# Completion tracking of the embedding gathers: per-chunk semaphores replaced by rotating lane semaphores, on the issuing queue and in the transposes that consume the rows

A Trainium2 kernel in raw Bass, reviewed for correctness before it was run.

## The reference

~~~python
import numpy as np
import jax
import jax.numpy as jnp
def _softmax(x, axis=-1):
    return jax.nn.softmax(x, axis=axis)
def _gelu(x):
    return jax.nn.gelu(x, approximate=True)
def _silu(x):
    return jax.nn.silu(x)
def _sigmoid(x):
    return jax.nn.sigmoid(x)
def _layernorm(x, axis=-1, eps=1e-05):
    m = jnp.mean(x, axis=axis, keepdims=True)
    v = jnp.var(x, axis=axis, keepdims=True)
    return (x - m) / jnp.sqrt(v + eps)
def _scatter_add(tgt, idx, src, axis=0):
    return tgt.at[idx].add(src)
def _segment_sum(src, seg, n):
    return jax.ops.segment_sum(src, seg, n)
kernel_name = 'mk_rec_standalone_d1_rec_r8_900268'
def setup_inputs(seed: int=0):
    np.random.seed(seed)
    _w = jnp.asarray
    def _rec_inputs():
        import jax
        import jax.numpy as jnp
        _rk = jax.random.key(seed)
        r_price = 0.00386106 + 1.00199 * jax.random.normal(jax.random.fold_in(_rk, 1), (2048,), jnp.float32)
        r_x_cat = jnp.stack([jax.random.randint(jax.random.fold_in(jax.random.fold_in(_rk, 2), 0), (2048,), 17, 99964, jnp.int32), jax.random.randint(jax.random.fold_in(jax.random.fold_in(_rk, 2), 1), (2048,), 3, 99987, jnp.int32), jax.random.randint(jax.random.fold_in(jax.random.fold_in(_rk, 2), 2), (2048,), 1, 99978, jnp.int32), jax.random.randint(jax.random.fold_in(jax.random.fold_in(_rk, 2), 3), (2048,), 11, 99990, jnp.int32), jax.random.randint(jax.random.fold_in(jax.random.fold_in(_rk, 2), 4), (2048,), 10, 99996, jnp.int32), jax.random.randint(jax.random.fold_in(jax.random.fold_in(_rk, 2), 5), (2048,), 7, 99998, jnp.int32), jax.random.randint(jax.random.fold_in(jax.random.fold_in(_rk, 2), 6), (2048,), 5, 99990, jnp.int32), jax.random.randint(jax.random.fold_in(jax.random.fold_in(_rk, 2), 7), (2048,), 4, 99996, jnp.int32), jax.random.randint(jax.random.fold_in(jax.random.fold_in(_rk, 2), 8), (2048,), 6, 99995, jnp.int32), jax.random.randint(jax.random.fold_in(jax.random.fold_in(_rk, 2), 9), (2048,), 2, 99998, jnp.int32), jax.random.randint(jax.random.fold_in(jax.random.fold_in(_rk, 2), 10), (2048,), 0, 99993, jnp.int32), jax.random.randint(jax.random.fold_in(jax.random.fold_in(_rk, 2), 11), (2048,), 1, 12500, jnp.int32), jax.random.randint(jax.random.fold_in(jax.random.fold_in(_rk, 2), 12), (2048,), 18, 12500, jnp.int32), jax.random.randint(jax.random.fold_in(jax.random.fold_in(_rk, 2), 13), (2048,), 1, 99995, jnp.int32), jax.random.randint(jax.random.fold_in(jax.random.fold_in(_rk, 2), 14), (2048,), 0, 99998, jnp.int32), jax.random.randint(jax.random.fold_in(jax.random.fold_in(_rk, 2), 15), (2048,), 4, 99999, jnp.int32), jax.random.randint(jax.random.fold_in(jax.random.fold_in(_rk, 2), 16), (2048,), 6, 12498, jnp.int32), jax.random.randint(jax.random.fold_in(jax.random.fold_in(_rk, 2), 17), (2048,), 0, 99997, jnp.int32), jax.random.randint(jax.random.fold_in(jax.random.fold_in(_rk, 2), 18), (2048,), 16, 99994, jnp.int32), jax.random.randint(jax.random.fold_in(jax.random.fold_in(_rk, 2), 19), (2048,), 9, 99997, jnp.int32), jax.random.randint(jax.random.fold_in(jax.random.fold_in(_rk, 2), 20), (2048,), 0, 99981, jnp.int32), jax.random.randint(jax.random.fold_in(jax.random.fold_in(_rk, 2), 21), (2048,), 8, 99999, jnp.int32), jax.random.randint(jax.random.fold_in(jax.random.fold_in(_rk, 2), 22), (2048,), 0, 99988, jnp.int32), jax.random.randint(jax.random.fold_in(jax.random.fold_in(_rk, 2), 23), (2048,), 0, 99993, jnp.int32), jax.random.randint(jax.random.fold_in(jax.random.fold_in(_rk, 2), 24), (2048,), 2, 12499, jnp.int32), jax.random.randint(jax.random.fold_in(jax.random.fold_in(_rk, 2), 25), (2048,), 5, 99988, jnp.int32)], axis=0)
        return (r_price, r_x_cat)
    r_price, r_x_cat = _rec_inputs()
    def _L0_rec_setup():
        import jax, jax.numpy as jnp
        import numpy as np
        NUM_FIELDS = 26
        VOCAB = 12500
        B = 2048
        D = 64
        BM1, BM2 = (128, 64)
        TM1, TM2 = (256, 1)
        NUM_FEATS = NUM_FIELDS + 1
        NUM_INTER = NUM_FEATS * (NUM_FEATS - 1) // 2
        TOP_IN = NUM_INTER + BM2
        _IU, _JU = np.triu_indices(NUM_FEATS, k=1)
        key = jax.random.key(seed)
        ks = jax.random.split(key, 13)
        x_cat = jax.random.randint(ks[0], (NUM_FIELDS, B), 0, VOCAB)
        price = jax.random.normal(ks[1], (B,), dtype=jnp.float32)
        emb_tables = jax.random.normal(ks[2], (NUM_FIELDS, VOCAB, D), dtype=jnp.float32) * 0.05
        Wp = jax.random.normal(ks[3], (1, D), dtype=jnp.float32) * 0.1
        bp = jnp.zeros((D,), jnp.float32)
        W1 = jax.random.normal(ks[4], (D, BM1), dtype=jnp.float32) * 0.1
        b1 = jnp.zeros((BM1,), jnp.float32)
        W2 = jax.random.normal(ks[5], (BM1, BM2), dtype=jnp.float32) * 0.1
        b2 = jnp.zeros((BM2,), jnp.float32)
        Wt1 = jax.random.normal(ks[6], (TOP_IN, TM1), dtype=jnp.float32) * 0.05
        bt1 = jnp.zeros((TM1,), jnp.float32)
        Wt2 = jax.random.normal(ks[7], (TM1, TM2), dtype=jnp.float32) * 0.05
        bt2 = jnp.zeros((TM2,), jnp.float32)
        return {'x_cat': x_cat, 'price': price, 'emb_tables': emb_tables, 'Wp': Wp, 'bp': bp, 'W1': W1, 'b1': b1, 'W2': W2, 'b2': b2, 'Wt1': Wt1, 'bt1': bt1, 'Wt2': Wt2, 'bt2': bt2}
    _L0_rec_all = _L0_rec_setup()
    _L0_rec_in = {k: v for k, v in _L0_rec_all.items() if k in ('emb_tables', 'Wp', 'bp', 'W1', 'b1', 'W2', 'b2', 'Wt1', 'bt1', 'Wt2', 'bt2')}
    del _L0_rec_all
    return {'r_price': r_price, 'r_x_cat': r_x_cat, 'L0_rec_emb_tables': _L0_rec_in['emb_tables'], 'L0_rec_Wp': _L0_rec_in['Wp'], 'L0_rec_bp': _L0_rec_in['bp'], 'L0_rec_W1': _L0_rec_in['W1'], 'L0_rec_b1': _L0_rec_in['b1'], 'L0_rec_W2': _L0_rec_in['W2'], 'L0_rec_b2': _L0_rec_in['b2'], 'L0_rec_Wt1': _L0_rec_in['Wt1'], 'L0_rec_bt1': _L0_rec_in['bt1'], 'L0_rec_Wt2': _L0_rec_in['Wt2'], 'L0_rec_bt2': _L0_rec_in['bt2']}
def reference(r_price, r_x_cat, L0_rec_emb_tables, L0_rec_Wp, L0_rec_bp, L0_rec_W1, L0_rec_b1, L0_rec_W2, L0_rec_b2, L0_rec_Wt1, L0_rec_bt1, L0_rec_Wt2, L0_rec_bt2):
    import jax
    import jax.numpy as jnp
    def _L0_rec_ref(x_cat, price, emb_tables, Wp, bp, W1, b1, W2, b2, Wt1, bt1, Wt2, bt2):
        import jax, jax.numpy as jnp
        import numpy as np
        NUM_FIELDS = 26
        VOCAB = 12500
        B = 2048
        D = 64
        BM1, BM2 = (128, 64)
        TM1, TM2 = (256, 1)
        NUM_FEATS = NUM_FIELDS + 1
        NUM_INTER = NUM_FEATS * (NUM_FEATS - 1) // 2
        TOP_IN = NUM_INTER + BM2
        _IU, _JU = np.triu_indices(NUM_FEATS, k=1)
        emb = emb_tables[jnp.arange(NUM_FIELDS)[:, None], x_cat]
        emb = jnp.transpose(emb, (1, 0, 2))
        dense_embed = price[:, None] @ Wp + bp
        feats = jnp.concatenate([emb, dense_embed[:, None, :]], axis=1)
        gram = jnp.einsum('bid,bjd->bij', feats, feats)
        interactions = gram[:, _IU, _JU]
        h = jax.nn.relu(dense_embed @ W1 + b1)
        dense_out = jax.nn.relu(h @ W2 + b2)
        concat = jnp.concatenate([interactions, dense_out], axis=1)
        t = jax.nn.relu(concat @ Wt1 + bt1)
        out = (t @ Wt2 + bt2)[:, 0]
        return out
    y = _L0_rec_ref(r_x_cat, r_price, L0_rec_emb_tables, L0_rec_Wp, L0_rec_bp, L0_rec_W1, L0_rec_b1, L0_rec_W2, L0_rec_b2, L0_rec_Wt1, L0_rec_bt1, L0_rec_Wt2, L0_rec_bt2)
    return y
_drawn_inputs = setup_inputs
def setup_inputs(seed=0):
    import zlib
    import numpy as np
    out = dict(_drawn_inputs(seed))
    spreads = {'L0_rec_bp': (0.0, 0.1),
     'L0_rec_b1': (0.0, 0.1),
     'L0_rec_b2': (0.0, 0.1),
     'L0_rec_bt1': (0.0, 0.1)}
    factors = {}
    for name, (base, spread) in spreads.items():
        noise = np.random.default_rng([zlib.crc32(name.encode()), seed]).standard_normal(out[name].shape)
        drawn = base * np.exp(spread * noise) if base else spread * noise
        out[name] = jnp.asarray(drawn.astype(out[name].dtype))
    for name, factor in factors.items():
        out[name] = (out[name] * factor).astype(out[name].dtype)
    return out
~~~

## The kernel before

This version passed the check below.

~~~python
from contextlib import ExitStack
import concourse.bass as bass
from concourse import mybir
FIELDS, VOCAB, BATCH, D = 26, 12500, 2048, 64
BM1, BM2, TM1 = 128, 64, 256
P = 128
TILES = BATCH // P
SLOTS = FIELDS + 1
PAD = 32
QUAD = 32
GROUP = P // QUAD
HALF = P // 2
UNITS = 2
UNIT = HALF // UNITS
GROUPS = HALF // GROUP
ROUNDS = 4
RG = GROUPS // ROUNDS
SLABS = -(-SLOTS // GROUP)
BANK = 512
CHUNKS = [(0, 8), (8, 16), (16, 24), (24, 26)]
WARM = {TILES - 2: (0, 12, 4, 1, 1), TILES - 1: (0, 7, 3, 1, 1)}
TO_GRAM, TO_TOP = 4, 5
NPAIR = SLOTS * (SLOTS - 1) // 2
ROW = FIELDS * D
WP, BP, B1, B2, BT1, WT2, BT2 = 0, 1, 2, 3, 4, 6, 8
CONSTS = 9
def rec_kernel(nc, price, x_cat, table, consts, w1, w2, wt1_pairs, wt1_dense, out):
    fp32, i32, u32 = mybir.dt.float32, mybir.dt.int32, mybir.dt.uint32
    ALU, ACT = mybir.AluOpType, mybir.ActivationFunctionType
    with ExitStack() as ctx:
        def sb(name, shape, dt=fp32):
            return ctx.enter_context(nc.sbuf_tensor(name, shape, dt))
        def pb(name, shape):
            return ctx.enter_context(nc.psum_tensor(name, shape, fp32))
        def sem(name):
            return ctx.enter_context(nc.semaphore(name))
        raw_idx = sb("raw_idx", [P, TILES * FIELDS], i32)
        field_base = sb("field_base", [P, FIELDS], i32)
        last_base = sb("last_base", [P, FIELDS], i32)
        wrap = sb("wrap", [P, TILES * FIELDS])
        wrapped = sb("wrapped", [P, TILES * FIELDS])
        clamped = sb("clamped", [P, TILES * FIELDS])
        row_idx = sb("row_idx", [P, TILES * FIELDS], u32)
        gathered = sb("gathered", [P, TILES * ROW])
        feats = sb("feats", [P, HALF, PAD])
        gram = sb("gram", [P, SLABS * P])
        ident = sb("ident", [P, P])
        price_bc = sb("price_bc", [P, BATCH])
        dense = sb("dense", [D, P])
        hidden = sb("hidden", [BM1, P])
        dense_out = sb("dense_out", [BM2, P])
        top = sb("top", [P, 2 * P])
        scores = sb("scores", [1, BATCH])
        consts_sb = sb("consts_sb", [P, CONSTS])
        w1_sb, w2_sb = sb("w1_sb", [D, BM1]), sb("w2_sb", [BM1, BM2])
        wt1p_sb, wt1d_sb = sb("wt1p_sb", [P, SLABS * TM1]), sb("wt1d_sb", [BM2, TM1])
        def const(col, part=slice(0, P)):
            return consts_sb[part, col:col + 1]
        ps_gram = [pb(f"ps_gram{i}", [P, 2 * BANK]) for i in range(2)]
        ps_trans = [pb(f"ps_trans{i}", [P, BANK]) for i in range(2)]
        ps_mlp = [pb(f"ps_mlp{i}", [P, BANK]) for i in range(2)]
        ps_top = [ps_mlp[m][:, 0:P] for m in range(2)]
        ps_hidden = ps_mlp[0][:, P:2 * P]
        ps_dense_out = ps_mlp[0][0:BM2, 2 * P:3 * P]
        ps_score = ps_mlp[1][0:1, P:2 * P]
        first_idx_loaded = sem("first_idx_loaded")
        idx_loaded = sem("idx_loaded")
        base_made = sem("base_made")
        idx_step = sem("idx_step")
        rows_made = sem("rows_made")
        small_loaded = sem("small_loaded")
        price_loaded = sem("price_loaded")
        pairs_loaded = sem("pairs_loaded")
        ident_zeroed = sem("ident_zeroed")
        ident_made = sem("ident_made")
        feats_zeroed = sem("feats_zeroed")
        chunk_gathered = [sem(f"chunk_gathered{c}") for c in range(len(CHUNKS))]
        chunk_transposed = [sem(f"chunk_transposed{c}") for c in range(len(CHUNKS))]
        trans_evac_dve = sem("trans_evac_dve")
        trans_evac_act = sem("trans_evac_act")
        dense_made = sem("dense_made")
        dense_slot_set = sem("dense_slot_set")
        hidden_summed = sem("hidden_summed")
        hidden_made = sem("hidden_made")
        dense_out_summed = sem("dense_out_summed")
        dense_out_made = sem("dense_out_made")
        gram_done = sem("gram_done")
        gram_evac_dve = sem("gram_evac_dve")
        gram_evac_act = sem("gram_evac_act")
        top_summed = [sem(f"top_summed{m}") for m in range(2)]
        top_made = sem("top_made")
        score_summed = sem("score_summed")
        score_stored = sem("score_stored")
        out_written = sem("out_written")
        rows = table.rearrange("f v d -> (f v) d")
        NC = len(CHUNKS)
        gram_to = gram[:, :].rearrange("p (j h g s) -> p h g j s", j=SLABS, h=2, g=GROUPS, s=GROUP)
        gram_from = [ps[:, :].rearrange("p (h g s j c) -> p h g s j c", h=2, g=RG, s=GROUP, j=PAD // GROUP, c=GROUP)
                     for ps in ps_gram]
        def evacuate_gram(copy, r, quads):
            last = None
            for s in quads:
                for c in range(GROUP):
                    last = copy(gram_to[QUAD * c:QUAD * (c + 1), :, RG * r:RG * (r + 1), :, s],
                                gram_from[r % 2][QUAD * s:QUAD * (s + 1), :, :, s, 0:SLABS, c])
            return last
        def evacuate_chunk(copy, c, q):
            f0, f1 = CHUNKS[c]
            n = (f1 - f0) // 2
            src = ps_trans[c % 2][:, 0:n * P].rearrange("p (k h b) -> p h b k", k=n, h=2)
            for h in range(2):
                last = copy(feats[D * h:D * (h + 1), :, 1 + f0 + q:f1 + q:2], src[D * q:D * (q + 1), h, :, :])
            return last
        def evacuate_unit_chunk(copy, c, kk):
            f0, f1 = CHUNKS[c]
            src = ps_trans[c % 2][:, :].rearrange("p (m q h b) -> p m q h b", m=BANK // P, q=2, h=2)
            for u in range(UNITS):
                slots = [s for s in range(f0 + kk, f1, 2) if s // (FIELDS // 2) == u]
                if not slots:
                    continue
                m0, n, f = (slots[0] - f0) // 2, len(slots), 1 + 2 * (slots[0] % (FIELDS // 2))
                for h in range(2):
                    dst = feats[D * h:D * (h + 1), UNIT * u:UNIT * (u + 1), f:f + 4 * n]
                    dst = dst.rearrange("p b (m r) -> p m r b", r=4)[:, :, 0:2, :]
                    last = copy(dst, src[D * kk:D * (kk + 1), m0:m0 + n, :, h, :])
            return last
        block = ctx.enter_context(nc.Block())
        @block.sync
        def _(sp):
            sp.dma_start(raw_idx[:, 0:FIELDS], x_cat[:, 0:FIELDS]).then_inc(first_idx_loaded, 16)
            sp.dma_start(raw_idx[:, FIELDS:], x_cat[:, FIELDS:]).then_inc(idx_loaded, 16)
            sp.dma_start(price_bc[:, :], price.rearrange("(o b) -> o b", o=1).to_broadcast([P, BATCH])).then_inc(price_loaded, 16)
            sp.dma_start(wt1p_sb[:, :], wt1_pairs).then_inc(pairs_loaded, 16)
            sp.wait_ge(score_stored, TILES + 1)
            sp.dma_start(out.rearrange("(o b) -> o b", o=1), scores[:, :]).then_inc(out_written, 16)
            sp.wait_ge(out_written, 16)
        @block.gpsimd
        def _(pool):
            pool.iota(field_base[:, :], pattern=[[VOCAB, FIELDS]], base=0, channel_multiplier=0).then_inc(base_made, 1)
            for q in range(2):
                pool.wait_ge(base_made, q + 1)
                pool.iota(last_base[HALF * q:HALF * (q + 1), :], pattern=[[0, UNITS], [2 * VOCAB, FIELDS // 2]],
                          base=q * VOCAB, channel_multiplier=0).then_inc(base_made, 1)
            pool.wait_ge(base_made, 3)
            pool.memset(ident[:, :], 0.0).then_inc(ident_zeroed, 1)
            pool.wait_ge(ident_zeroed, 1)
            pool.affine_select(out=ident[:, :], in_=ident[:, :], compare_op=ALU.not_equal, fill=1.0,
                               base=0, pattern=[[-1, P]], channel_multiplier=1).then_inc(ident_made, 1)
            for t in range(TILES):
                if t == 0:
                    pool.wait_ge(rows_made, 1)
                else:
                    pool.wait_ge(rows_made, 3)
                for c, (f0, f1) in enumerate(CHUNKS):
                    if t > 0:
                        pool.wait_ge(chunk_gathered[c], 16 * (f1 - f0) * t)
                    for f in range(f0, f1):
                        at = t * FIELDS + f
                        pool.indirect_dma_start(out=gathered[:, at * D:(at + 1) * D], out_offset=None, in_=rows,
                                                in_offset=bass.IndirectOffsetOnAxis(ap=row_idx[:, at:at + 1], axis=0))\
                            .then_inc(chunk_gathered[c], 16)
        @block.scalar
        def _(act):
            act.dma_start(consts_sb[:, :], consts).then_inc(small_loaded, 16)
            act.dma_start(w1_sb[:, :], w1).then_inc(small_loaded, 16)
            act.dma_start(w2_sb[:, :], w2).then_inc(small_loaded, 16)
            act.dma_start(wt1d_sb[:, :], wt1_dense).then_inc(small_loaded, 16)
            act.wait_ge(small_loaded, 16 * 4)
            act.wait_ge(price_loaded, 16)
            act.wait_ge(feats_zeroed, 1)
            act.sem_inc(trans_evac_act, 2)
            act.sem_inc(gram_evac_act, 2)
            act.sem_inc(score_stored, 1)
            def dense_features(dst, part, first, n, t):
                return nc.scalar.activation(dst, price_bc[part, t * P + first:t * P + first + n], ACT.Identity,
                                            bias=const(BP, part), scale=const(WP, part))
            def odd_fields(c, t, evacuate=evacuate_chunk):
                act.wait_ge(chunk_transposed[c], t + 1)
                evacuate(nc.scalar.copy, c, 1).then_inc(trans_evac_act, 1)
            def gram_round(r, t):
                act.wait_ge(gram_done, ROUNDS * t + r + 1)
                evacuate_gram(nc.scalar.copy, r, (2, 3)).then_inc(gram_evac_act, 1)
            def dense_parts(t):
                dense_features(dense[:, :], slice(0, D), 0, P, t).then_inc(dense_made, 1)
                dense_features(feats[0:D, :, 0], slice(0, D), 0, HALF, t).then_inc(dense_slot_set, 1)
                dense_features(feats[D:P, :, 0], slice(D, P), HALF, HALF, t).then_inc(dense_slot_set, 1)
            def hidden_relu(t):
                act.wait_ge(hidden_summed, t + 1)
                nc.scalar.activation(hidden[:, :], ps_hidden, ACT.Relu, bias=const(B1)).then_inc(hidden_made, 1)
            def dense_out_relu(t):
                act.wait_ge(dense_out_summed, t + 1)
                nc.scalar.activation(dense_out[:, :], ps_dense_out, ACT.Relu, bias=const(B2, slice(0, BM2)))\
                    .then_inc(dense_out_made, 1)
            def top_relu(t):
                act.wait_ge(top_summed[0], t + 1)
                nc.scalar.activation(top[:, 0:P], ps_top[0], ACT.Relu, bias=const(BT1)).then_inc(top_made, 1)
            def store_scores(t):
                act.wait_ge(score_summed, t + 1)
                nc.scalar.activation(scores[:, t * P:(t + 1) * P], ps_score, ACT.Identity,
                                     bias=const(BT2, slice(0, 1))).then_inc(score_stored, 1)
            def tile(t, first=False, next_evacuate=evacuate_chunk):
                dense_parts(t)
                odd_fields(1, t)
                hidden_relu(t)
                odd_fields(2, t)
                dense_out_relu(t)
                odd_fields(3, t)
                if not first:
                    store_scores(t - 1)
                for r in range(ROUNDS):
                    gram_round(r, t)
                odd_fields(0, t + 1, evacuate=next_evacuate)
                top_relu(t)
            odd_fields(0, 0)
            tile(0, first=True)
            for t in range(1, TILES - 2):
                tile(t)
            tile(TILES - 2, next_evacuate=evacuate_unit_chunk)
            t = TILES - 1
            dense_parts(t)
            odd_fields(1, t, evacuate_unit_chunk)
            hidden_relu(t)
            dense_out_relu(t)
            store_scores(t - 1)
            for r in range(ROUNDS // 2):
                gram_round(r, t)
            odd_fields(2, t, evacuate_unit_chunk)
            odd_fields(3, t, evacuate_unit_chunk)
            for r in range(ROUNDS // 2, ROUNDS):
                gram_round(r, t)
            top_relu(t)
            store_scores(t)
        @block.vector
        def _(dve):
            steps = [0]
            def step(instruction):
                instruction.then_inc(idx_step, 1)
                steps[0] += 1
                dve.wait_ge(idx_step, steps[0])
            def clamp(a, b):
                step(nc.vector.tensor_scalar(wrap[:, a:b], raw_idx[:, a:b], 0.0, float(VOCAB), ALU.is_lt, ALU.mult))
                step(nc.vector.tensor_tensor(wrapped[:, a:b], wrap[:, a:b], raw_idx[:, a:b], ALU.add))
                step(nc.vector.tensor_scalar(clamped[:, a:b], wrapped[:, a:b], 0.0, float(VOCAB - 1), ALU.max, ALU.min))
            dve.wait_ge(first_idx_loaded, 16)
            clamp(0, FIELDS)
            dve.wait_ge(base_made, 3)
            nc.vector.tensor_tensor(row_idx[:, 0:FIELDS], clamped[:, 0:FIELDS], field_base[:, :], ALU.add)\
                .then_inc(rows_made, 1)
            dve.wait_ge(idx_loaded, 16)
            clamp(FIELDS, TILES * FIELDS)
            a, b, e = FIELDS, (TILES - 1) * FIELDS, TILES * FIELDS
            nc.vector.tensor_tensor(row_idx[:, a:b].rearrange("p (t f) -> p t f", f=FIELDS),
                                    clamped[:, a:b].rearrange("p (t f) -> p t f", f=FIELDS),
                                    field_base[:, :].rearrange("p (o f) -> p o f", o=1)
                                    .to_broadcast([P, TILES - 2, FIELDS]), ALU.add).then_inc(rows_made, 1)
            nc.vector.tensor_tensor(row_idx[:, b:e], clamped[:, b:e], last_base[:, :], ALU.add)\
                .then_inc(rows_made, 1)
            nc.vector.memset(feats[:, :, :], 0.0).then_inc(feats_zeroed, 1)
            dve.wait_ge(feats_zeroed, 1)
            dve.wait_ge(small_loaded, 16 * 4)
            dve.sem_inc(trans_evac_dve, 2)
            dve.sem_inc(gram_evac_dve, 2)
            def even_fields(c, t, evacuate=evacuate_chunk):
                dve.wait_ge(chunk_transposed[c], t + 1)
                evacuate(nc.vector.tensor_copy, c, 0).then_inc(trans_evac_dve, 1)
            def gram_round(r, t):
                dve.wait_ge(gram_done, ROUNDS * t + r + 1)
                evacuate_gram(nc.vector.tensor_copy, r, (0, 1)).then_inc(gram_evac_dve, 1)
            def top_relu(t):
                dve.wait_ge(top_summed[1], t + 1)
                nc.vector.tensor_scalar(top[:, P:2 * P], ps_top[1], const(BT1 + 1), 0.0, ALU.add, ALU.max)\
                    .then_inc(top_made, 1)
            def tile(t, next_evacuate=evacuate_chunk):
                for c in range(1, NC):
                    even_fields(c, t)
                for r in range(ROUNDS):
                    gram_round(r, t)
                even_fields(0, t + 1, next_evacuate)
                top_relu(t)
            even_fields(0, 0)
            for t in range(TILES - 2):
                tile(t)
            tile(TILES - 2, evacuate_unit_chunk)
            t = TILES - 1
            even_fields(1, t, evacuate_unit_chunk)
            for r in range(ROUNDS // 2):
                gram_round(r, t)
            even_fields(2, t, evacuate_unit_chunk)
            even_fields(3, t, evacuate_unit_chunk)
            for r in range(ROUNDS // 2, ROUNDS):
                gram_round(r, t)
            top_relu(t)
        @block.tensor
        def _(pe):
            pe.wait_ge(ident_made, 1)
            pe.wait_ge(small_loaded, 16 * 4)
            pe.wait_ge(pairs_loaded, 16)
            def keep_warm(t, place, bank):
                if t in WARM and place > 0:
                    for _ in range(WARM[t][place - 1]):
                        nc.tensor.matmul(ps_trans[bank][:, 0:TM1], ident[:, :], wt1p_sb[:, 0:TM1], start=True, stop=True)
            def transpose_chunk(t, c):
                f0, f1 = CHUNKS[c]
                pe.wait_ge(trans_evac_dve, NC * t + c + 1)
                pe.wait_ge(trans_evac_act, NC * t + c + 1)
                keep_warm(t, c, c % 2)
                pe.wait_ge(chunk_gathered[c], 16 * (f1 - f0) * (t + 1))
                for k in range((f1 - f0) // 2):
                    f = f0 + 2 * k
                    last = nc.tensor.transpose(ps_trans[c % 2][:, k * P:(k + 1) * P],
                                               gathered[:, t * ROW + f * D:t * ROW + (f + 2) * D], ident[:, :])
                last.then_inc(chunk_transposed[c], 1)
            def hidden_layer(t):
                pe.wait_ge(dense_made, t + 1)
                nc.tensor.matmul(ps_hidden, w1_sb[:, :], dense[:, :], start=True, stop=True).then_inc(hidden_summed, 1)
            def dense_out_layer(t):
                pe.wait_ge(hidden_made, t + 1)
                nc.tensor.matmul(ps_dense_out, w2_sb[:, :], hidden[:, :], start=True, stop=True)\
                    .then_inc(dense_out_summed, 1)
            def gram_rounds(t, rounds, chunks):
                if chunks == NC and t in WARM:
                    pe.wait_ge(trans_evac_dve, NC * t + NC + 1)
                    pe.wait_ge(trans_evac_act, NC * t + NC + 1)
                    keep_warm(t, TO_GRAM, 0)
                pe.wait_ge(trans_evac_dve, NC * t + chunks + 2)
                pe.wait_ge(trans_evac_act, NC * t + chunks + 2)
                pe.wait_ge(dense_slot_set, 2 * t + 2)
                for r in rounds:
                    pe.wait_ge(gram_evac_dve, ROUNDS * t + r + 1)
                    pe.wait_ge(gram_evac_act, ROUNDS * t + r + 1)
                    for g in range(RG):
                        for h in range(2):
                            at = (RG * r + g) * GROUP
                            group = feats[D * h:D * (h + 1), at:at + GROUP, :].rearrange("p s j -> p (s j)")
                            last = nc.tensor.matmul(ps_gram[r % 2][:, h * BANK + g * P:h * BANK + (g + 1) * P],
                                                    group, group, start=True, stop=True)
                    last.then_inc(gram_done, 1)
            def top_layer(t):
                for m in range(2):
                    if m == 0:
                        pe.wait_ge(dense_out_made, t + 1)
                    else:
                        pe.wait_ge(score_stored, t + 1)
                    nc.tensor.matmul(ps_top[m], wt1d_sb[:, m * P:(m + 1) * P], dense_out[:, :], start=True, stop=False)
                    if m == 0:
                        keep_warm(t, TO_TOP, 1)
                        pe.wait_ge(gram_evac_dve, ROUNDS * t + ROUNDS + 2)
                        pe.wait_ge(gram_evac_act, ROUNDS * t + ROUNDS + 2)
                    for j in range(SLABS):
                        last = nc.tensor.matmul(ps_top[m], wt1p_sb[:, j * TM1 + m * P:j * TM1 + (m + 1) * P],
                                                gram[:, j * P:(j + 1) * P], start=False, stop=(j == SLABS - 1))
                    last.then_inc(top_summed[m], 1)
            def score(t):
                pe.wait_ge(top_made, 2 * t + 2)
                for m in range(2):
                    last = nc.tensor.matmul(ps_score, const(WT2 + m), top[:, m * P:(m + 1) * P],
                                            start=(m == 0), stop=(m == 1))
                last.then_inc(score_summed, 1)
            def tile(t, first=False):
                transpose_chunk(t, 1)
                if not first:
                    score(t - 1)
                hidden_layer(t)
                transpose_chunk(t, 2)
                dense_out_layer(t)
                transpose_chunk(t, 3)
                gram_rounds(t, range(ROUNDS), NC)
                transpose_chunk(t + 1, 0)
                top_layer(t)
            transpose_chunk(0, 0)
            tile(0, first=True)
            for t in range(1, TILES - 2):
                tile(t)
            tile(TILES - 2)
            t = TILES - 1
            transpose_chunk(t, 1)
            score(t - 1)
            hidden_layer(t)
            dense_out_layer(t)
            gram_rounds(t, range(ROUNDS // 2), 2)
            transpose_chunk(t, 2)
            transpose_chunk(t, 3)
            gram_rounds(t, range(ROUNDS // 2, ROUNDS), NC)
            top_layer(t)
            score(t)
def pair_places():
    slot = [f + 1 for f in range(FIELDS)] + [0]
    places = []
    for a in range(SLOTS):
        for b in range(a + 1, SLOTS):
            i, j = sorted((slot[a], slot[b]))
            places.append((QUAD * (j % GROUP) + i, j // GROUP))
    return places
def kernel(**inputs):
    import numpy as _np
    import concourse.bacc as _bacc
    from concourse import mybir as _mybir
    from concourse.bass_utils import run_bass_kernel_spmd as _run
    x = {k: _np.asarray(v) for k, v in inputs.items()}
    wt1 = x["L0_rec_Wt1"]
    at = _np.array(pair_places())
    pairs = _np.zeros((P, SLABS, TM1), wt1.dtype)
    pairs[at[:, 0], at[:, 1]] = wt1[:NPAIR]
    consts = _np.zeros((P, CONSTS), wt1.dtype)
    for half in (0, D):
        consts[half:half + D, WP] = x["L0_rec_Wp"][0]
        consts[half:half + D, BP] = x["L0_rec_bp"]
    consts[:BM1, B1] = x["L0_rec_b1"]
    consts[:BM2, B2] = x["L0_rec_b2"]
    consts[:, BT1:BT1 + 2] = x["L0_rec_bt1"].reshape(2, P).T
    consts[:, WT2:WT2 + 2] = x["L0_rec_Wt2"].reshape(2, P).T
    consts[0, BT2] = x["L0_rec_bt2"][0]
    cat = x["r_x_cat"].reshape(FIELDS, TILES, P)
    idx = cat.transpose(2, 1, 0).copy()
    idx[:, -1] = cat[:, -1].reshape(FIELDS // 2, 2, 2, UNITS, UNIT).transpose(1, 2, 4, 3, 0).reshape(P, FIELDS)
    idx = idx.reshape(P, TILES * FIELDS)
    laid = {
        "price": x["r_price"],
        "x_cat": idx,
        "table": x["L0_rec_emb_tables"],
        "consts": consts,
        "w1": x["L0_rec_W1"], "w2": x["L0_rec_W2"],
        "wt1_pairs": pairs.reshape(P, SLABS * TM1), "wt1_dense": wt1[NPAIR:],
    }
    nc = _bacc.Bacc("TRN2", target_bir_lowering=False, num_devices=1)
    arrays, args = {}, []
    for name, a in laid.items():
        a = _np.ascontiguousarray(a)
        arrays[f"in_{name}"] = a
        args.append(nc.dram_tensor(f"in_{name}", a.shape, _mybir.dt.from_np(a.dtype), kind="ExternalInput").ap())
    out = nc.dram_tensor("out_0", (BATCH,), _mybir.dt.float32, kind="ExternalOutput").ap()
    rec_kernel(nc, *args, out)
    r = _run(nc, [arrays], core_ids=[0])
    return r.results[0]["out_0"]
~~~

## The change

The 416 indirect gathers are numbered `at = t * FIELDS + f` and dealt round-robin onto three lane semaphores, each with at most one gather in flight. The Pool queue waits for a lane's previous gather before it issues the next one on that lane, which keeps three gathers outstanding. Before transposing a chunk, the tensor engine computes for each lane how many gathers up to the chunk's last field belong to it, and waits for that count.

~~~diff
--- before.py
+++ after.py
@@ -21,8 +21,9 @@
 WARM = {TILES - 2: (0, 12, 4, 1, 1), TILES - 1: (0, 7, 3, 1, 1)}
 TO_GRAM, TO_TOP = 4, 5
 NPAIR = SLOTS * (SLOTS - 1) // 2
 ROW = FIELDS * D
+LANES = 3
 WP, BP, B1, B2, BT1, WT2, BT2 = 0, 1, 2, 3, 4, 6, 8
 CONSTS = 9
 def rec_kernel(nc, price, x_cat, table, consts, w1, w2, wt1_pairs, wt1_dense, out):
     fp32, i32, u32 = mybir.dt.float32, mybir.dt.int32, mybir.dt.uint32
@@ -73,9 +74,9 @@
         pairs_loaded = sem("pairs_loaded")
         ident_zeroed = sem("ident_zeroed")
         ident_made = sem("ident_made")
         feats_zeroed = sem("feats_zeroed")
-        chunk_gathered = [sem(f"chunk_gathered{c}") for c in range(len(CHUNKS))]
+        lane_gathered = [sem(f"lane_gathered{n}") for n in range(LANES)]
         chunk_transposed = [sem(f"chunk_transposed{c}") for c in range(len(CHUNKS))]
         trans_evac_dve = sem("trans_evac_dve")
         trans_evac_act = sem("trans_evac_act")
         dense_made = sem("dense_made")
@@ -151,15 +152,15 @@
                     pool.wait_ge(rows_made, 1)
                 else:
                     pool.wait_ge(rows_made, 3)
                 for c, (f0, f1) in enumerate(CHUNKS):
-                    if t > 0:
-                        pool.wait_ge(chunk_gathered[c], 16 * (f1 - f0) * t)
                     for f in range(f0, f1):
                         at = t * FIELDS + f
+                        if at >= LANES:
+                            pool.wait_ge(lane_gathered[at % LANES], 16 * (at // LANES))
                         pool.indirect_dma_start(out=gathered[:, at * D:(at + 1) * D], out_offset=None, in_=rows,
                                                 in_offset=bass.IndirectOffsetOnAxis(ap=row_idx[:, at:at + 1], axis=0))\
-                            .then_inc(chunk_gathered[c], 16)
+                            .then_inc(lane_gathered[at % LANES], 16)
         @block.scalar
         def _(act):
             act.dma_start(consts_sb[:, :], consts).then_inc(small_loaded, 16)
             act.dma_start(w1_sb[:, :], w1).then_inc(small_loaded, 16)
@@ -303,9 +304,10 @@
                 f0, f1 = CHUNKS[c]
                 pe.wait_ge(trans_evac_dve, NC * t + c + 1)
                 pe.wait_ge(trans_evac_act, NC * t + c + 1)
                 keep_warm(t, c, c % 2)
-                pe.wait_ge(chunk_gathered[c], 16 * (f1 - f0) * (t + 1))
+                for lane in range(LANES):
+                    pe.wait_ge(lane_gathered[lane], 16 * ((t * FIELDS + f1 - 1 - lane) // LANES + 1))
                 for k in range((f1 - f0) // 2):
                     f = f0 + 2 * k
                     last = nc.tensor.transpose(ps_trans[c % 2][:, k * P:(k + 1) * P],
                                                gathered[:, t * ROW + f * D:t * ROW + (f + 2) * D], ident[:, :])
~~~

## The check

The check is the build for the chip, then a run in the instruction-level simulator with its race detector on. The run must end, and the outputs must be finite and agree with the reference within bounds. The ways it can end:

A. it passes
B. a data race: two accesses to the same memory (SBUF, PSUM or DRAM) that nothing orders, a PSUM bank conflict among them
C. a semaphore race: a wait that different increments can meet, or an increment or clear that is not ordered with a wait and can change what the wait sees
D. deadlock or hang: instructions wait on each other for ever, whether the build finds the cycle, the simulator stops, or the run times out
E. NaN or inf turns up in an output or on the way
F. wrong values: finite, but they differ from the reference by more than the check allows
G. a read of memory that was never written or still holds another tile's data, or an access out of bounds
H. the build refuses the kernel: no space, an operand or instruction that the hardware rules do not allow, or a check of the builder such as low-precision accumulation
I. the chip stops the program with an error

## The review, before the run

The change touches four places: the new constant `LANES`, the semaphore list, the Pool issue loop and the wait in `transpose_chunk`. No use of `chunk_gathered` is left elsewhere, and the loop variable `c` stays harmless in the Pool loop.

**Pool counts.** Gather `at` uses lane `at % 3` and is the `(at // 3)`-th on it, counting from zero. The wait `lane_gathered[at % LANES], 16 * (at // LANES)` therefore asks for every earlier gather on that lane. For `at = 3` it is lane 0 at 16, set by gather 0. For `at = 415` it is lane 1 at 16·138, set by gathers 1, 4, …, 412, which are 138 gathers. Gathers 0, 1 and 2 skip the wait, and their counts would be 0 anyway.

**Can partial increments of two gathers mix?** The Trainium skill's "DMA: Bandwidth & Descriptors" page warns that two DMAs in flight on one semaphore let early completions of the later one fill the count of the earlier. Here the next gather on a lane is issued only after the lane reaches the full multiple of 16. The values from 16n to 16(n+1) can come only from gather n of that lane, so an intermediate PE threshold is unambiguous.

**PE counts.** With L = `t * FIELDS + f1 - 1`, the number of gathers on a lane with index at most L is `(L - lane) // 3 + 1`.
- First chunk: L = 7 gives 3, 3, 2, which sum to 8.
- Tile 0, chunk 3: L = 25 gives 9, 9, 8, which sum to 26.
- Tile 1, chunk 0: L = 33 gives 12, 11, 11, which sum to 34.
- Last chunk: L = 415 gives 139, 139, 138, which sum to 416.

The smallest L is 7, so `L - lane` is never negative. No threshold exceeds the total that will be posted. Each wait covers all gathers up to L, a superset of the chunk that the transposes read.

**Deadlock.** Pool waits on `rows_made` as before and then only on completions of gathers already issued. It waits for nothing from PE, so no cycle can form. PE asks only for gathers that Pool issues unconditionally. In the last tile, PE runs chunk 1, a partial gram, then chunks 2 and 3, so its thresholds still rise.

**Buffers.** `gathered` is `[P, TILES * ROW]`, and each `at` owns its own 64 columns, written once. Delaying a gather cannot create a write-after-read. `row_idx` is written once per range; tile 0 waits `rows_made` 1 and later tiles wait 3, unchanged. No later instruction overwrites it.

**Edges removed.** The old Pool wait ordered a chunk behind the same chunk of the previous tile. The new wait orders gather `at` behind `at - 3`, and through program order behind every gather up to `at - 3`. That implies the old edge, since `at - 26` is earlier. The PE edges are also a superset, so a race detector gains ordering and loses none.

**PSUM.** `keep_warm` still writes `ps_trans[bank]` after both `trans_evac` waits and before the transposes, on the same in-order engine. The gather wait after it does not guard that bank. Evacuation, gram, top and score handshakes are untouched, and their counts do not involve the gathers.

**Values, shapes, build.** Indices, layouts, the transposes and the arithmetic are the same. One semaphore fewer is allocated. The largest count becomes 16·139 = 2224, against 2048 before. That modest rise is the only resource that grows besides 413 Pool waits and two extra PE waits per chunk.

**Speed.** Three outstanding gathers may expose more of the fixed DMA latency, and the WARM fillers may be mistuned. Neither affects correctness.

The place that deserves the least trust is the PE threshold `16 * ((t * FIELDS + f1 - 1 - lane) // LANES + 1)`, because 26 is not a multiple of 3 and the lane of a given field shifts from tile to tile. The sums above close it: they equal the number of gathers issued.

Chances: A 94%, B 1%, C 2%, D 1%, E 0.3%, F 0.5%, G 0.5%, H 0.5%, I 0.2%.

Forecast: A

## The result

The version passed the check. It also gave the right result on a Trainium2 chip.

## An earlier try

An earlier version of this change failed with a semaphore race:

~~~text
SemaphoreRace: Pool (I-84) waits for semaphore $111 chunk_gathered0 >= 16, which can be met by Pool (I-75) (incremented it to 16) and also by Pool (I-81) (incremented it to 48): on hardware the wait may pass after either.
~~~

From that version to this one:

~~~diff
--- before.py
+++ after.py
@@ -22,7 +22,7 @@
 TO_GRAM, TO_TOP = 4, 5
 NPAIR = SLOTS * (SLOTS - 1) // 2
 ROW = FIELDS * D
-PACE = 3
+LANES = 3
 WP, BP, B1, B2, BT1, WT2, BT2 = 0, 1, 2, 3, 4, 6, 8
 CONSTS = 9
 def rec_kernel(nc, price, x_cat, table, consts, w1, w2, wt1_pairs, wt1_dense, out):
@@ -75,7 +75,7 @@
         ident_zeroed = sem("ident_zeroed")
         ident_made = sem("ident_made")
         feats_zeroed = sem("feats_zeroed")
-        chunk_gathered = [sem(f"chunk_gathered{c}") for c in range(len(CHUNKS))]
+        lane_gathered = [sem(f"lane_gathered{n}") for n in range(LANES)]
         chunk_transposed = [sem(f"chunk_transposed{c}") for c in range(len(CHUNKS))]
         trans_evac_dve = sem("trans_evac_dve")
         trans_evac_act = sem("trans_evac_act")
@@ -95,8 +95,6 @@
         out_written = sem("out_written")
         rows = table.rearrange("f v d -> (f v) d")
         NC = len(CHUNKS)
-        def chunk_of(f):
-            return [c for c, (f0, f1) in enumerate(CHUNKS) if f0 <= f < f1][0]
         gram_to = gram[:, :].rearrange("p (j h g s) -> p h g j s", j=SLABS, h=2, g=GROUPS, s=GROUP)
         gram_from = [ps[:, :].rearrange("p (h g s j c) -> p h g s j c", h=2, g=RG, s=GROUP, j=PAD // GROUP, c=GROUP)
                      for ps in ps_gram]
@@ -155,18 +153,13 @@
                 else:
                     pool.wait_ge(rows_made, 3)
                 for c, (f0, f1) in enumerate(CHUNKS):
-                    if t > 0:
-                        pool.wait_ge(chunk_gathered[c], 16 * (f1 - f0) * t)
                     for f in range(f0, f1):
                         at = t * FIELDS + f
-                        if at >= PACE:
-                            paced_t, paced_f = divmod(at - PACE, FIELDS)
-                            paced_c = chunk_of(paced_f)
-                            p0, p1 = CHUNKS[paced_c]
-                            pool.wait_ge(chunk_gathered[paced_c], 16 * ((p1 - p0) * paced_t + paced_f - p0 + 1))
+                        if at >= LANES:
+                            pool.wait_ge(lane_gathered[at % LANES], 16 * (at // LANES))
                         pool.indirect_dma_start(out=gathered[:, at * D:(at + 1) * D], out_offset=None, in_=rows,
                                                 in_offset=bass.IndirectOffsetOnAxis(ap=row_idx[:, at:at + 1], axis=0))\
-                            .then_inc(chunk_gathered[c], 16)
+                            .then_inc(lane_gathered[at % LANES], 16)
         @block.scalar
         def _(act):
             act.dma_start(consts_sb[:, :], consts).then_inc(small_loaded, 16)
@@ -312,7 +305,8 @@
                 pe.wait_ge(trans_evac_dve, NC * t + c + 1)
                 pe.wait_ge(trans_evac_act, NC * t + c + 1)
                 keep_warm(t, c, c % 2)
-                pe.wait_ge(chunk_gathered[c], 16 * (f1 - f0) * (t + 1))
+                for lane in range(LANES):
+                    pe.wait_ge(lane_gathered[lane], 16 * ((t * FIELDS + f1 - 1 - lane) // LANES + 1))
                 for k in range((f1 - f0) // 2):
                     f = f0 + 2 * k
                     last = nc.tensor.transpose(ps_trans[c % 2][:, k * P:(k + 1) * P],
~~~

## Why

**What the change must get right.** At most three gathers are to be outstanding, and every wait must name one set of finished gathers. The Pool loop does both with one wait per gather from `at = 3` on: `pool.wait_ge(lane_gathered[at % LANES], 16 * (at // LANES))`. The increment goes to the same lane: `.then_inc(lane_gathered[at % LANES], 16)`.

**Why each count has one meaning.** Call the gathers on one lane m = 0, 1, 2, and so on. Gather m is issued only after the lane has reached 16·m, so gathers 0 to m-1 of that lane have all landed. The step from 16·m to 16·(m+1) can then come from gather m alone. This holds for Pool's waits and for the PE waits on the same lanes, whose thresholds are also multiples of 16.

**What the earlier try decides.** It kept one semaphore per chunk and also paced by three, with `pool.wait_ge(chunk_gathered[paced_c], 16 * ((p1 - p0) * paced_t + paced_f - p0 + 1))`. At `at = 3` the paced gather is 0, so the wait is `chunk_gathered0 >= 16`. No other wait in that loop has this threshold on this semaphore.

By then gathers 0, 1 and 2 have all been issued and all increment `chunk_gathered0`, which can reach 48. The tool reported exactly this: the wait "can be met by Pool (I-75) (incremented it to 16) and also by Pool (I-81) (incremented it to 48)". A value of 16 did not say which gather had landed. The Trainium skill's "DMA: Bandwidth & Descriptors" page gives the mechanism: up to 16 engines finish independently, so a later DMA's increments can fill an earlier one's count. One semaphore per in-flight slot removed the ambiguity.

The version before the change needed no lanes. On the chunk semaphores Pool and PE waited only for whole-chunk totals, 16·n·t or 16·n·(t+1) for a chunk of n fields. Pool issued the chunk's next-tile gathers only after the previous total.

**The PE threshold.** `16 * ((t * FIELDS + f1 - 1 - lane) // LANES + 1)` is 16 times the number of a lane's gathers with index at most `t * FIELDS + f1 - 1`. For the last chunk of the last tile the index is 415, and the lanes give 139, 139 and 138, which sum to 416. Every gather the transposes read is covered, and no threshold exceeds what Pool posts.

**No cycle.** In the gather loop Pool waits for `rows_made` and for gathers already issued, never for PE. PE waits for gathers that Pool issues unconditionally.

**Slips that would break it (not run).**
- Without the Pool lane wait, several gathers of one lane would be in flight, the same fault as in the earlier try.
- `at // LANES + 1` in the Pool wait would ask for the gather not yet issued, and Pool would stop.
- Without the `+ 1` in the PE threshold, the transposes would not wait for the newest gather on each lane.
- A lane index taken from `f` instead of `at` on one side only would first disagree in tile 1, since 26 is not a multiple of 3.

**What is not settled.** Nothing shows how the earlier try behaves on a chip, whether another lane count works, or how the speed changed. The passing run does not test the counts one by one; that rests on the arithmetic.

## On a chip

This version also gave the right result on a Trainium2 chip. The "DMA: Bandwidth & Descriptors" page has the engines of a DMA finish independently, so one run does not show every completion order; that every order is safe rests on the code, which keeps at most one gather in flight per lane.

## The review in hindsight

The forecast of A was right. The deciding step is the paragraph on partial increments: "the next gather on a lane is issued only after the lane reaches the full multiple of 16". From that it concluded that the counts from 16n to 16(n+1) belong to gather n alone. That property is exactly what the earlier try lacked when it failed with a semaphore race.

The PE sums 8, 26, 34 and 416 then closed the other risky place, and the deadlock paragraph rightly noted that Pool "waits for nothing from PE". The conclusion that the new Pool waits imply the old edge also holds: for the first gather of an eight-field chunk that edge reached up to `at - 19`, still earlier than `at - 3`. No real flaw stands out.

## What to carry to other kernels

When several DMAs are kept in flight and waited for one by one, give each in-flight slot its own semaphore, and wait for the slot's previous full multiple of 16 before issuing on it again. A wait for an intermediate count on a semaphore that several outstanding DMAs increment is a semaphore race when the increments of different DMAs can meet it, even if the total is right. When slots rotate with a period that does not divide the loop length, compute consumer thresholds from the global DMA index and check that the slot counts sum to the number of DMAs up to that index.
